# A change to a kernel

A Trainium2 kernel in raw Bass. Each change is traced through the code before it is run; then its result is given, and at the end why.

## The inputs

From the reference program:

~~~python
kernel_name = 'mk_gnn_ffn_d1_gnn_r32_958f5f'
~~~

The reference program's inputs, by name, type and shape:

~~~text
x: float32 [3125, 256]
src: int32 [50000]
dst: int32 [50000]
edge_attr_5: float32 [50000, 5]
node_type_19: int32 [3125]
L0_gnn_Wk: float32 [19, 256, 192]
L0_gnn_bk: float32 [19, 192]
L0_gnn_Wq: float32 [19, 256, 192]
L0_gnn_bq: float32 [19, 192]
L0_gnn_Wv: float32 [19, 256, 192]
L0_gnn_bv: float32 [19, 192]
L0_gnn_Wa: float32 [19, 512, 256]
L0_gnn_ba: float32 [19, 256]
L0_gnn_gamma: float32 [19, 256]
L0_gnn_beta: float32 [19, 256]
L0_gnn_w_time: float32 [32]
L0_gnn_b_time: float32 [32]
L0_ffn_gate_w: float32 [256, 16]
L0_ffn_gate_b: float32 [16]
L0_ffn_w1: float32 [16, 256, 512]
L0_ffn_b1: float32 [16, 512]
L0_ffn_w2: float32 [16, 512, 256]
L0_ffn_b2: float32 [16, 256]
L0_ffn_gamma: float32 [256]
L0_ffn_beta: float32 [256]
~~~

## The kernel

This version passes the check below. Parts that the changes do not touch are left out, as marked.

~~~python
from contextlib import ExitStack
import concourse.bass as bass
from concourse import mybir
P = 128
F32 = mybir.dt.float32
BF16 = mybir.dt.bfloat16
I32 = mybir.dt.int32
ALU = mybir.AluOpType
ACT = mybir.ActivationFunctionType
AX_X = mybir.AxisListType.X
RMAX = bass.bass_isa.ReduceOp.max
NODES = 3125
EDGES = 50000
TILES = -(-NODES // P)
TYPES = 19
IN = 256
KC = IN // P
PROJ = 192
TD = 32
HEADS = 4
DK = 56
HD = HEADS * DK
HEAD_SCALE = 1.0 / 56.0 ** 0.5
EPS = 1e-5
WCOLS = 2 * PROJ + DK
ROW = 2 * HD
# ... lines 27 to 29 left out
EC = 400
HG = 20
C = 4
BLOCKS = 2 * TILES
WIN = 8
WCOL = WIN * C
GMAX = -(-(2 * EDGES // C + BLOCKS + 4 * WIN) // 16) * 16
UNITS = EC // 4
PAD_SLOT = 1.3e7
ROUND = 1.5 * 2.0 ** 23
# ... lines 40 to 46 stand in the diff
EW = KC * FF + FC * IN + FC
class Chain:
    def __init__(self, eng, sem):
        self.eng, self.sem, self.base, self.n = eng, sem, 0, 0
# ... lines 51 to 58 stand in the diff
    def at(self, base):
        self.base, self.n = base, 0
def build(nc, cst, ids, attr, x, types, Wk, Wv, Wq, bk, bv, bq, Wa, ba, gb, wt, bt,
          gate_w, gate_b, ew, b2, fgb, out):
    with ExitStack() as ctx:
        def sb(name, shape, dt=F32):
# ... lines 65 to 76 stand in the diff
        fills_i = sb("fills_i", [P, 4], I32)
# ... lines 78 to 91 stand in the diff
            def __init__(self, at=0):
                self.at = at
            def take(self, *shape, dt=F32):
                n = 1
                for s in shape:
                    n *= s
                words = n if dt != BF16 else (n + 1) // 2
                v = arena[:, self.at:self.at + words]
                self.at += words
                assert self.at <= ARENA, self.at
                if dt != F32:
                    v = v.bitcast(dt)
                if len(shape) == 2:
                    v = v.rearrange("p (a b) -> p a b", a=shape[0])
                elif len(shape) == 3:
                    v = v.rearrange("p (a b c) -> p a b c", a=shape[0], b=shape[1])
                elif len(shape) == 4:
                    v = v.rearrange("p (a b c d) -> p a b c d", a=shape[0], b=shape[1], c=shape[2])
                return v
        bank = [ctx.enter_context(nc.psum_tensor(f"bank{i}", [P, 512], F32)) for i in range(8)]
        s1 = Arena()
        ids_i = s1.take(2, EC, dt=I32)
        tmp_i = s1.take(2, EC, dt=I32)
        idf = s1.take(2, EC)
# ... lines 116 to 122 stand in the diff
        identb = s1.take(P, dt=BF16)
        lohs = s1.take(2, 4, 2, dt=BF16)
        oht = s1.take(2, 4, P)
        junk = s1.take(4, P)
        ohhf = s1.take(4, TILES)
        selp = s1.take(4, 2, TILES)
        selv = s1.take(4, 2)
        rank = s1.take(4)
        rtot = s1.take(4)
        rank_i = s1.take(4, dt=I32)
        quad_i = s1.take(4, dt=I32)
        quad = s1.take(4)
# ... lines 135 to 141 stand in the diff
        maxdeg = s1.take(TILES)
        chunks_i = s1.take(TILES, dt=I32)
        chunks = s1.take(TILES)
        startf = s1.take(BLOCKS + 1)
        fillf = s1.take(4)
        at_hist = s1.at
# ... lines 148 to 156 left out
        bq_rest = s2.take(PROJ - DK)
        xt = s2.take(KC, P)
        xtile = s2.take(2, IN)
        oh_type = s2.take(P)
        kvt = s2.take(ROW)
# ... lines 162 to 184 stand in the diff
        at_b = s4.at
        w_low = s4.take(TYPES, IN)
        xm4 = arena[:, at_b:at_b + TYPES * IN].rearrange("p (t k n) -> p t k n", t=TYPES, k=KC)
        b_out = s4.take(IN)
# ... lines 189 to 213 left out
        gb16 = s5.take(EXPERTS)
        b2_sb = s5.take(IN)
        gt_sb = s5.take(P)
        gstat = s5.take(EXPERTS)
# ... lines 218 to 230 stand in the diff
        def chunk_range(eng, b):
            lo = eng.value_load(start_i[0:1, bass.ds(b, 1)], min_val=0, max_val=GMAX - 64)
            hi = eng.value_load(start_i[0:1, bass.ds(b + 1, 1)], min_val=1, max_val=GMAX - 48)
            return lo, hi
        def chunk_total(eng):
            return eng.value_load(start_i[0:1, BLOCKS:BLOCKS + 1], min_val=BLOCKS, max_val=GMAX - 48)
        def flat(ap):
            return ap.rearrange("p o n -> p (o n)")
        @block.sync
        def _(sp):
            sp.dma_start(con[:, :], cst).then_inc(S["s_con"], 16)
# ... lines 242 to 245 left out
            for k in range(2):
                sp.dma_start(kv[0:1, HD * k:HD * k + HD], zero[0:1, 0:HD]).then_inc(S["s_kvz"], 16)
            for l in range(2):
                sp.wait_ge(S["s_start"], l + 1)
                lo = sp.value_load(fills_i[0:1, 2 * l:2 * l + 1], min_val=0, max_val=GMAX // 16 - 1)
                hi = sp.value_load(fills_i[0:1, 2 * l + 1:2 * l + 2], min_val=1, max_val=GMAX // 16)
                with sp.Fori(lo, hi, 1) as i:
                    sp.dma_start(ell_fill[bass.ds(i, 1), :, :].rearrange("o p w -> (o p) w"),
                                 zero[:, :]).then_inc(S["s_fill"], 16)
            sp.wait_ge(S["s_slot"], 2 * UNITS)
            sp.wait_ge(s_sc[0], 64 * UNITS)
            sp.wait_ge(s_sc[1], 64 * UNITS)
            for k in range(KC):
                sp.dma_start(w_kvq[:, k, :, 0:PROJ], Wk[:, k, :, :]).then_inc(S["s_w"], 16)
                sp.dma_start(w_kvq[:, k, :, PROJ:2 * PROJ], Wv[:, k, :, :]).then_inc(S["s_w"], 16)
                sp.dma_start(w_kvq[:, k, :, 2 * PROJ:WCOLS], Wq[:, k, :, 0:DK]).then_inc(S["s_w"], 16)
                sp.dma_start(q_rest[:, k, :, :], Wq[:, k, :, DK:PROJ]).then_inc(S["s_w"], 16)
            sp.dma_start(b_kvq[0:TYPES, 0:PROJ], bk).then_inc(S["s_w"], 16)
            sp.dma_start(b_kvq[0:TYPES, PROJ:2 * PROJ], bv).then_inc(S["s_w"], 16)
            sp.dma_start(b_kvq[0:TYPES, 2 * PROJ:WCOLS], bq[:, 0:DK]).then_inc(S["s_w"], 16)
            sp.dma_start(bq_rest[0:TYPES, :], bq[:, DK:PROJ]).then_inc(S["s_w"], 16)
            sp.dma_start(typrow_i, types.to_broadcast([P, TILES * P])).then_inc(S["s_typ"], 16)
            with sp.Fori(0, TILES, 1) as t:
                row = sp.snap(t * P + 1)
                sp.wait_ge(S["s_kout"], 3 * t + 3)
                sp.dma_start(kv[bass.ds(row, P), :], kvt).then_inc(S["s_kvw"], 16)
            sp.wait_ge(S["s_kvw"], 16 * TILES)
            total = chunk_total(sp)
            sp.dma_start(wtb[:, 0, :], wt.to_broadcast([P, TD])).then_inc(S["s_wt"], 16)
            sp.dma_start(wtb[:, 1, :], bt.to_broadcast([P, TD])).then_inc(S["s_wt"], 16)
# ... lines 276 to 297 stand in the diff
                    sp.wait_ge(S["s_w4m"], 1)
                sp.dma_start(w_low, Wa[:, KC + k, :, :]).then_inc(s_w4[k], 16)
            sp.dma_start(b_out[0:TYPES, :], ba).then_inc(S["s_gb"], 16)
            sp.dma_start(gb_sb[0:TYPES, :], gb).then_inc(S["s_gb"], 16)
            sp.dma_start(typrow4_i, types.to_broadcast([P, TILES * P])).then_inc(S["s_typ4"], 16)
# ... lines 303 to 308 left out
            sp.dma_start(fgb_sb, fgb.to_broadcast([P, 2 * IN])).then_inc(S["s_w5"], 16)
# ... lines 310 to 323 left out
        def _(pool):
            pool.memset(dummy[:, :], 0.0).then_inc(S["s_hold"], 1)
            def hold(n):
                pool.wait_ge(S["s_hold"], n)
                pool.tensor_tensor(dummy[:, 0:1], dummy[:, 1:2], dummy[:, 2:3], ALU.add).then_inc(S["s_hold"], 1)
            for l in range(2):
# ... lines 330 to 332 left out
                hi = pool.value_load(fills_i[0:1, 2 * l + 1:2 * l + 2], min_val=1, max_val=GMAX // 16)
                pool.wait_ge(S["s_fill"], 16 * hi)
                hold(1 + l * (UNITS + 1))
                with pool.Fori(0, UNITS // 2, 1) as i:
                    for b in range(2):
                        pool.wait_ge(S["s_slot"], 2 * i + b + 1 + l * UNITS)
                        hold(2 * i + b + 2 + l * (UNITS + 1))
                        for c in range(4):
                            pool.indirect_dma_start(
                                out=ell, out_offset=bass.IndirectOffsetOnAxis(ap=slot[:, b, c:c + 1], axis=0),
                                in_=stage[:, b, c, :], in_offset=None, bounds_check=GMAX * C * P - 1,
                                oob_is_err=False).then_inc(s_sc[b], 16)
            total = chunk_total(pool)
# ... lines 346 to 371 stand in the diff
            act.wait_ge(S["s_attr"], 16)
            for l in range(2):
                for k, src in enumerate((0, 1 + l, 2 - l)):
                    act.activation(pay[:, l, :, 1 + k:2 + k], attr_sb[:, :, src:src + 1], ACT.Ln, bias=1.0)\
# ... lines 376 to 386 left out
            def typed_in(t, first=False):
# ... lines 388 to 390 left out
                act.copy(xt, bank[2][:, 0:IN].rearrange("p (k n) -> p k n", k=KC)).then_inc(S["s_xt"], 1)
            def kv_out(t, first=False):
                act.wait_ge(S["s_kmm"], TYPES * (t + 1))
                if not first:
                    act.wait_ge(S["s_kvw"], 16 * t)
                act.copy(kvt[:, 0:PROJ], bank[3][:, 0:PROJ]).then_inc(S["s_kout"], 1)
                act.copy(kvt[:, HD:HD + PROJ], bank[3][:, PROJ:2 * PROJ]).then_inc(S["s_kout"], 1)
                act.copy(flat(qs[:, bass.ds(t, 1), :]), bank[3][:, 2 * PROJ:WCOLS]).then_inc(S["s_kout"], 1)
            typed_in(0, True)
            typed_in(1)
            kv_out(0, True)
            with act.Fori(1, TILES - 1, 1) as t:
# ... lines 403 to 429 stand in the diff
                    act.wait_ge(S["s_m4"], TYPES * t)
                act.copy(xt4, bank[2][:, 0:IN].rearrange("p (k n) -> p k n", k=KC)).then_inc(S["s_xt4"], 1)
            typed_in4(0, True)
            with act.Fori(1, TILES, 1) as t:
# ... lines 434 to 437 left out
            def turned5(t, b):
                act.wait_ge(S["s_tp5"], t + 1)
                src = bank[b][:, 0:IN].rearrange("p (k n) -> p k n", k=KC)
                act.copy(tt5[:, b, :, :], src)
                act.copy(xn2t[:, :, bass.ds(t * P, P)], src).then_inc(S["s_t5"], 1)
# ... lines 443 to 447 left out
            act.activation(top[:, 3, :], top[:, 2, :], ACT.Exp).then_inc(S["s_e5d"], 1)
            with act.Fori(0, TILES, 1) as t:
                act.wait_ge(S["s_gtp"], t + 1)
                act.copy(gt_sb[0:EXPERTS, :], bank[2][0:EXPERTS, 0:P]).then_inc(S["s_gt"], 1)
            def relu(e, b, gi, first=False):
                it = (2 * e + b) * NG + gi
                hb = (b * NG + gi) % 2
                for f in range(FC):
                    for hh in range(2):
# ... lines 457 to 459 left out
                        act.activation(ht[:, hb, f, hh * HALF:(hh + 1) * HALF], bank[2 * (f % 2) + hh][:, 0:HALF],
                                       ACT.Relu, bias=wexp[:, b, EW - FC + f:EW - FC + f + 1]).then_inc(S["s_relu"], 1)
# ... lines 462 to 471 left out
        def _(pe):
            def counts(n, b, l, first=False):
# ... lines 474 to 476 left out
                for c in range(HG):
                    last = pe.matmul(bank[b][:, c * TILES:(c + 1) * TILES], ohl[:, b, c, :],
                                     ohh[:, b, c, 0:TILES], start=True, stop=True)
                last.then_inc(S["s_hps"], 1)
            def places(i, b, l):
# ... lines 482 to 486 left out
                for c in range(4):
                    pe.matmul(bank[4 + b][:, c * P:(c + 1) * P], lohs[:, b, c, 0:1].to_broadcast([P, P]),
                              identb, start=True, stop=False)
                    last = pe.matmul(bank[4 + b][:, c * P:(c + 1) * P], lohs[:, b, c, 1:2].to_broadcast([P, P]),
                                     identb, start=False, stop=True)
                last.then_inc(S["s_copy"], 1)
                pe.wait_ge(S["s_oht"], n)
                for c in range(4):
                    pe.matmul(bank[6 + b][:, (2 * c) * TILES:(2 * c + 1) * TILES], oht[:, b, c, :],
                              flat(excl[:, bass.ds((2 * i + b) * 4 + c, 1), :]), start=True, stop=True)
                    last = pe.matmul(bank[6 + b][:, (2 * c + 1) * TILES:(2 * c + 2) * TILES], oht[:, b, c, :],
                                     base, start=True, stop=True)
                last.then_inc(S["s_pg"], 1)
# ... lines 500 to 508 left out
            def turn(t, b, first=False):
# ... lines 510 to 512 left out
                for k in range(KC):
                    last = pe.transpose(bank[2][:, k * P:(k + 1) * P], xtile[:, b, k * P:(k + 1) * P], ident)
                last.then_inc(S["s_tp"], 1)
            def typed(t, first=False):
                pe.wait_ge(S["s_ohty"], t + 1)
# ... lines 518 to 520 left out
                for y in range(TYPES):
                    pe.wait_ge(S["s_mask"], TYPES * t + y + 1)
                    for k in range(KC):
                        last = pe.matmul(bank[3][:, 0:WCOLS], xm[:, y, k, :], w_kvq[:, k, y, :], start=False,
                                         stop=(y == TYPES - 1 and k == KC - 1))
                    last.then_inc(S["s_kmm"], 1)
# ... lines 527 to 529 left out
            with pe.Fori(0, (TILES - 3) // 2, 1) as i:
                for b in range(2):
                    turn(2 * i + b + 2, b)
                    typed(2 * i + b + 1)
# ... lines 534 to 551 stand in the diff
                    pe.wait_ge(S["s_xt4"], t)
                for k in range(KC):
                    last = pe.transpose(bank[2][:, k * P:(k + 1) * P], xtile4[:, b, k * P:(k + 1) * P], ident)
                last.then_inc(S["s_tp4"], 1)
            def typed4(t, first=False):
# ... lines 557 to 560 left out
                for y in range(TYPES):
                    pe.wait_ge(S["s_m4"], TYPES * t + y + 1)
                    for k in range(KC):
                        last = pe.matmul(bank[3][:, 0:IN], xm4[:, y, k, :], w_out[:, k, y, :], start=False,
                                         stop=(y == TYPES - 1 and k == KC - 1))
                    last.then_inc(S["s_mm4"], 1)
# ... lines 567 to 581 left out
            def turn5(t, b):
                pe.wait_ge(S["s_x5"], t + 1)
                for k in range(KC):
                    last = pe.transpose(bank[b][:, k * P:(k + 1) * P], xt5[:, b, k * P:(k + 1) * P], ident)
                last.then_inc(S["s_tp5"], 1)
# ... lines 587 to 605 left out
            def hidden(e, b, gi, first=False):
# ... lines 607 to 609 left out
                for f in range(FC):
                    for hh in range(2):
                        if not first or f > 1:
                            pe.wait_ge(S["s_relu"], it * FC * 2 + f * 2 + hh - 3)
                        for k in range(KC):
                            last = pe.matmul(bank[2 * (f % 2) + hh][:, 0:HALF],
# ... lines 616 to 618 left out
                        last.then_inc(S["s_hp"], 1)
            def outs(e, b, gi, first=False):
# ... lines 621 to 623 left out
                for ti in range(TPG):
# ... lines 625 to 629 left out
                    for f in range(FC):
                        last = pe.matmul(place, ht[:, hb, f, ti * P:(ti + 1) * P],
                                         wexp[:, b, KC * FF + f * IN:KC * FF + (f + 1) * IN],
                                         start=(f == 0), stop=(f == FC - 1))
                    last.then_inc(S["s_op"], 1)
# ... lines 635 to 649 left out
        def _(dve):
            ch = Chain(dve, S["s_dve"])
            dve.memset(zero[:, :], 0.0).then_inc(S["s_zero"], 1)
# ... lines 653 to 657 left out
            ch.mark(dve.tensor_copy(idf, ids_i))
            ch.link(dve.tensor_scalar(tmp_i, ids_i, P - 1, None, ALU.bitwise_and))
            ch.link(dve.tensor_copy(lof, tmp_i))
            ch.mark(dve.tensor_copy(lohb[:, :, :, 0], lof))
            ch.link(dve.tensor_scalar(tmp_i, ids_i, 7, None, ALU.logical_shift_right))
            ch.link(dve.tensor_copy(hif, tmp_i))
# ... lines 664 to 669 stand in the diff
                    dve.wait_ge(S["s_hps"], n - 1 + l * GROUPS)
                at = bass.ds(n * HG, HG)
                dve.tensor_tensor(ohl[:, b, :, :], iota.unsqueeze(1).to_broadcast([P, HG, P]),
                                  lof[:, l, at].unsqueeze(2).to_broadcast([P, HG, P]), ALU.is_equal)
                dve.tensor_tensor(ohh[:, b, :, 0:TILES], iota[:, 0:TILES].unsqueeze(1).to_broadcast([P, HG, TILES]),
                                  hif[:, l, at].unsqueeze(2).to_broadcast([P, HG, TILES]), ALU.is_equal)\
# ... lines 676 to 678 left out
            def slots(u, b, l, first=False):
# ... lines 680 to 682 left out
                dve.tensor_scalar(oht[:, b, :, :], bank[2 + b][:, :].rearrange("p (c n) -> p c n", c=4), pidx, None,
                                  ALU.is_equal).then_inc(S["s_oht"], 1)
                for c in range(4):
                    ins = dve.scalar_tensor_tensor(junk[:, c, :], bank[4 + b][:, c * P:(c + 1) * P],
# ... lines 687 to 707 left out
                if not first:
                    dve.wait_ge(s_sc[b], 64 * ((u + l * UNITS) // 2))
# ... lines 710 to 779 left out
            with dve.Fori(0, TILES, 1) as t:
                dve.bn_stats(flat(stats[:, bass.ds(t, 1), :]), flat(xn[:, bass.ds(t, 1), :])).then_inc(S["s_dvs"], 1)
# ... lines 782 to 793 left out
            def tile_in(t, b, first=False):
# ... lines 795 to 797 left out
                dve.tensor_scalar(xtile[:, b, :], tl, mean[:, bass.ds(t, 1)], rstd[:, bass.ds(t, 1)],
                                  ALU.subtract, ALU.mult).then_inc(S["s_xtile"], 1)
                dve.wait_ge(S["s_xtile"], t + 1)
                dve.tensor_scalar(tl, xtile[:, b, :], 0.0, None, ALU.add).then_inc(S["s_xn"], 1)
            def masks(t, first=False):
                if not first:
                    dve.wait_ge(S["s_kmm"], TYPES * (t - 1) + 1)
                dve.tensor_scalar(oh_type[0:TYPES, :], typrow[0:TYPES, bass.ds(t * P, P)], pidx[0:TYPES, :], None,
                                  ALU.is_equal).then_inc(S["s_ohty"], 1)
# ... lines 807 to 822 left out
            masks(TILES - 1)
            dve.wait_ge(S["s_kvw"], 16 * TILES)
            dve.wait_ge(S["s_xn"], TILES)
# ... lines 826 to 921 stand in the diff
            ch.wait()
            ch.link(dve.reciprocal(inv, inv))
            for k in range(KC):
# ... lines 925 to 929 left out
            def tile_in4(t, b, first=False):
                if not first:
                    dve.wait_ge(S["s_tp4"], t - 1)
                for l in range(2):
                    blk = bass.ds(t + l * TILES, 1)
# ... lines 935 to 937 left out
                c4.wait()
                c4.link(dve.tensor_tensor(xtile4[:, b, 0:HD], part[:, 0, :], part[:, 1, :], ALU.add))
                dve.tensor_tensor(xtile4[:, b, HD:IN], flat(esum[:, bass.ds(t, 1), :]),
                                  flat(esum[:, bass.ds(t + TILES, 1), :]), ALU.add).then_inc(S["s_x4"], 1)
            def one_hot4(t):
                dve.tensor_scalar(oh_type4[0:TYPES, :], typrow4[0:TYPES, bass.ds(t * P, P)], pidx[0:TYPES, :], None,
                                  ALU.is_equal).then_inc(S["s_oht4"], 1)
# ... lines 945 to 955 left out
            def residual4(t):
# ... lines 957 to 960 left out
                dve.bn_stats(flat(stats[:, bass.ds(t, 1), :]), tl).then_inc(S["s_bn"], 1)
# ... lines 962 to 1037 left out
            dve.tensor_tensor(top[:, 2, :], top[:, 1, :], top[:, 0, :], ALU.subtract).then_inc(S["s_e5"], 1)
# ... lines 1039 to 1045 left out
            def bias5(t, first=False):
                if not first:
                    dve.wait_ge(S["s_mo"], t)
                dve.tensor_scalar(gstat, flat(gate[:, bass.ds(t, 1), :]), 0.0, None, ALU.add).then_inc(S["s_gst"], 1)
# ... lines 1050 to 1067 left out
            with dve.Fori(0, TILES, 1) as t:
                dve.bn_stats(flat(stats[:, bass.ds(t, 1), :]), flat(moe[:, bass.ds(t, 1), :])).then_inc(S["s_bn"], 1)
# ... lines 1070 to 1078 left out
def kernel(x, src, dst, edge_attr_5, node_type_19, L0_gnn_Wk, L0_gnn_bk, L0_gnn_Wq, L0_gnn_bq, L0_gnn_Wv, L0_gnn_bv,
           L0_gnn_Wa, L0_gnn_ba, L0_gnn_gamma, L0_gnn_beta, L0_gnn_w_time, L0_gnn_b_time, L0_ffn_gate_w,
           L0_ffn_gate_b, L0_ffn_w1, L0_ffn_b1, L0_ffn_w2, L0_ffn_b2, L0_ffn_gamma, L0_ffn_beta):
    import numpy as np
    import concourse.bacc as bacc
    from concourse import mybir as mb
    from concourse.bass_utils import run_bass_kernel_spmd as run
    def rows_first(a, *shape):
# ... lines 1087 to 1093 stand in the diff
    attr = edge(edge_attr_5, 0).reshape(P, EC, 5)
    pad_n = TILES * P - NODES
    xp = np.concatenate([np.asarray(x), np.zeros((pad_n, IN), f32)])
    types = np.concatenate([np.asarray(node_type_19), np.zeros(pad_n, np.int32)])[None]
    by_type = lambda w: np.asarray(w).reshape(TYPES, -1, P, w.shape[-1]).transpose(2, 1, 0, 3)
    w1 = np.asarray(L0_ffn_w1).reshape(EXPERTS, KC, P, FF).transpose(0, 2, 1, 3).reshape(EXPERTS, P, KC * FF)
    w2 = np.asarray(L0_ffn_w2).reshape(EXPERTS, FC, P, IN).transpose(0, 2, 1, 3).reshape(EXPERTS, P, FC * IN)
    b1 = np.asarray(L0_ffn_b1).reshape(EXPERTS, FC, P).transpose(0, 2, 1)
    ins = dict(
        cst=cst, ids=ids, attr=attr, x=xp, types=types, Wk=by_type(L0_gnn_Wk), Wv=by_type(L0_gnn_Wv),
# ... lines 1104 to 1119 left out
~~~

## The check

Each version is built for the chip and then run in the instruction-level simulator with its race detector on. The run must end, and the outputs must be finite and agree with the reference within bounds. A version can fail by a data race, a semaphore race, a deadlock, NaN or inf, wrong values, a read of memory that it has not written, or a refusal by the build. The simulator fills memory that was never written with NaN and refuses most reads of bytes that still belong to an earlier tile. The race detector takes semaphore waits and drains, with what follows from them, as order. Queue order serves between TensorE's matmuls and transposes, except in the row-tile case below; on another engine it does not order a compute instruction's write after an earlier compute instruction's read, whatever the distance. It also counts as data races, when nothing orders them, two engines on one PSUM bank and 32-partition quadrant, reads included; two matmuls from different row tiles of one tiling mode into one bank and quadrant; and two Pool instructions in which different Q7 cores both read or both write the same 16 partitions, the cores being counted from each operand's start partition. A wait on an engine's compute instruction covers its earlier compute instructions. Most reads of SBUF or PSUM bytes last written under another tensor's name are refused, padding included.

## Change 1, to the kernel above

~~~diff
--- before.py
+++ after.py
@@ -40,7 +40,13 @@
 TWO_PI = 6.283185307179586
 PEN = -1e30
 MINIT = -1e20
-PVW = HEADS * (DK + 1) + TD
+SUMW = HEADS * (DK + 1)
+PVW = SUMW + TD
+PAY = 5
+PCOL = 2 * C
+PW = 3 * TD
+AHEAD = WIN // 2 + 2
+RING = 4
 TPG = 5
 NG = TILES // TPG
 HALF = TPG * P // 2
@@ -51,8 +57,8 @@
     def mark(self, ins):
         ins.then_inc(self.sem, 1)
         self.n += 1
-    def wait(self):
-        self.eng.wait_ge(self.sem, self.base + self.n)
+    def wait(self, n=None):
+        self.eng.wait_ge(self.sem, self.base + (self.n if n is None else n))
     def link(self, ins):
         self.mark(ins)
         self.wait()
@@ -65,12 +71,13 @@
             return ctx.enter_context(nc.sbuf_tensor(name, shape, dt))
         def sem(name):
             return ctx.enter_context(nc.semaphore(name))
-        ell = nc.dram_tensor("ell", [GMAX * C * P, 4], F32, kind="Internal").ap()
+        ell = nc.dram_tensor("ell", [GMAX * C * P, PAY], F32, kind="Internal").ap()
         kv = nc.dram_tensor("kv", [TILES * P + 1, ROW], F32, kind="Internal").ap()
         ell_fill = ell.rearrange("(n p r) w -> n p (r w)", p=P, r=16 * C)
         ell_win = ell.rearrange("(n i p c) w -> n p i (c w)", i=WIN, p=P, c=C)
-        con = sb("con", [P, 3 * P + 1])
+        con = sb("con", [P, 3 * P + 1 + 4 * PCOL])
         ident, iota, tri, pidx = con[:, 0:P], con[:, P:2 * P], con[:, 2 * P:3 * P], con[:, 3 * P:3 * P + 1]
+        embsel = con[:, 3 * P + 1:]
         xn = sb("xn", [P, TILES, IN])
         qs = sb("qs", [P, TILES, DK])
         start_i = sb("start_i", [P, BLOCKS + 1], I32)
@@ -78,14 +85,15 @@
         stats = sb("stats", [P, TILES, 6])
         lnv = sb("lnv", [P, 6, TILES])
         mean, rstd = lnv[:, 0, :], lnv[:, 5, :]
-        acc = sb("acc", [P, BLOCKS, HEADS, DK + 1])
-        esum = sb("esum", [P, BLOCKS, TD])
-        zero = sb("zero", [P, 256])
+        acc_all = sb("acc", [P, BLOCKS, PVW])
+        acc = acc_all[:, :, 0:SUMW].rearrange("p b (h d) -> p b h d", h=HEADS)
+        esum = acc_all[:, :, SUMW:PVW]
+        zero = sb("zero", [P, 16 * C * PAY])
         dummy = sb("hold_in", [P, 4])
         init_done = sb("init_done", [P, 1])
         ones = sb("ones", [P, TILES])
         ones_row = sb("ones_row", [1, P])
-        accflat = acc[:, :, :, :].rearrange("p a b c -> p (a b c)")
+        accflat = acc_all[:, :, :].rearrange("p a b -> p (a b)")
         ARENA = 26600
         arena = sb("arena", [P, ARENA])
         class Arena:
@@ -116,7 +124,7 @@
         hif = s1.take(2, EC)
         lohb = s1.take(2, EC, 2, dt=BF16)
         lof = s1.take(2, EC)
-        pay = s1.take(2, EC, 4)
+        pay = s1.take(2, EC, PAY)
         pay_i = pay.bitcast(I32)
         ohl = s1.take(2, HG, P, dt=BF16)
         ohh = s1.take(2, HG, TILES + 1, dt=BF16)
@@ -135,7 +143,7 @@
         padp = s1.take(4)
         slotf = s1.take(4)
         slot = s1.take(2, 4, dt=I32)
-        stage = s1.take(2, 4, 4)
+        stage = s1.take(2, 4, PAY)
         stage_i = stage.bitcast(I32)
         base = s1.take(TILES)
         deg = s1.take(TILES)
@@ -162,23 +170,24 @@
         typrow = accflat[:, 0:TILES * P]
         typrow_i = typrow.bitcast(I32)
         s3 = Arena()
-        payw = s3.take(2 * WCOL, 4)
+        payw = s3.take(RING * WCOL, PAY)
         payw_i = payw.bitcast(I32)
         emb = s3.take(2 * WCOL, 3, TD)
-        rnd = s3.take(WCOL, 3, TD)
-        valid = s3.take(2 * WCOL)
+        piece = s3.take(P)
+        piecet = s3.take(P)
+        rnd = s3.take(2, C * PW)
+        embw = s3.take(PCOL, 3, TD)
+        embb = s3.take(PCOL, 3, TD)
         penal = s3.take(2 * WCOL)
-        idx = [s3.take(C, dt=I32) for _ in range(2)]
-        rows = [s3.take(C, ROW) for _ in range(2)]
+        roundc = s3.take(1)
+        idx = [s3.take(C, dt=I32) for _ in range(4)]
+        rows = s3.take(4 * C, ROW)
         qe = s3.take(C, DK)
         prod = s3.take(C, HEADS, DK)
-        att = s3.take(C, HEADS)
-        cmax = s3.take(HEADS)
-        mrun = s3.take(HEADS)
-        mnew = s3.take(HEADS)
+        att = [s3.take(C + 1, HEADS) for _ in range(2)]
         ex = [s3.take(C + 1, HEADS) for _ in range(2)]
-        pe_ = [s3.take(C + 1, HEADS) for _ in range(2)]
-        pv = [s3.take(C, PVW) for _ in range(2)]
+        pv = [s3.take(C + 1, SUMW) for _ in range(2)]
+        pvh = [v.rearrange("p c (h d) -> p c h d", h=HEADS) for v in pv]
         wtb = s3.take(2, TD)
         s4 = Arena()
         w_out = s4.take(KC, TYPES, IN)
@@ -218,13 +227,14 @@
         fgb_sb = s5.take(2 * IN)
         names = """s_con s_ids s_attr s_x s_wt s_w s_typ s_out s_dve s_ln s_sq s_zero s_oh s_hps s_hcp s_deg s_mdeg
             s_start s_rows s_copy s_oht s_pg s_slot s_hold s_fill s_kvz s_log s_xtile s_tp s_xt s_mask s_kmm s_kout
-            s_kvw s_ohty s_payw s_idx s_gap0 s_gap1 s_ang s_dvw s_emb s_ex s_pe s_pvd s_dv3 s_pa0 s_pa1 s_g0 s_g1
+            s_kvw s_ohty s_payw s_idx s_gap s_ang s_dvw s_emb s_ex s_pe s_pvd s_dv3 s_pa0 s_pa1 s_g0 s_g1 s_g2 s_g3 s_pvc s_ptp s_ptc s_pang s_rnd s_pen
             s_pool3 s_sc0 s_sc1 s_agg s_init s_dvf s_dvs s_xn
             s_last s_w40 s_w41 s_w4m s_gb s_typ4 s_x4 s_tp4 s_xt4 s_m4 s_mm4 s_y4 s_oht4
             s_bn s_xraw s_gbp s_z4 s_x5 s_tp5 s_t5 s_w5 s_gps s_lg s_xn2 s_e5 s_e5d s_gst s_gtp
             s_gt s_b2p s_hp s_relu s_op s_acc5 s_we0 s_we1 s_o5 s_dv4 s_mo""".split()
         S = {n: sem(n) for n in names}
-        s_g, s_gap, s_pa, s_sc = ([S[f"{n}{i}"] for i in range(2)] for n in ("s_g", "s_gap", "s_pa", "s_sc"))
+        s_pa, s_sc = ([S[f"{n}{i}"] for i in range(2)] for n in ("s_pa", "s_sc"))
+        s_g = [S[f"s_g{i}"] for i in range(4)]
         s_we, s_w4 = [S["s_we0"], S["s_we1"]], [S["s_w40"], S["s_w41"]]
         block = ctx.enter_context(nc.Block())
         GROUPS = EC // HG
@@ -276,22 +286,24 @@
             def window(w, at):
                 sp.dma_start(payw[:, at, :].rearrange("p (i c) w -> p i (c w)", c=C),
                              ell_win[w, :, :, :].rearrange("o p i w -> (o p) i w")).then_inc(S["s_payw"], 16)
-            window(slice(0, 1), slice(0, WCOL))
-            sp.wait_ge(S["s_payw"], 16)
-            window(slice(1, 2), slice(WCOL, 2 * WCOL))
-            angles_done, indices_done, loaded = (sp.alloc_register(n) for n in ("ang", "ind", "load"))
-            with sp.Fori(2, (total - 1) // WIN + 2, 1) as w:
-                at, w_at = sp.snap((w % 2) * WCOL), sp.snap(w)
-                sp.reg_mov(angles_done, w - 1)
-                sp.reg_mov(indices_done, WIN * (w - 1))
+            for w in range(RING - 1):
+                if w:
+                    sp.wait_ge(S["s_payw"], 16 * w)
+                window(slice(w, w + 1), slice(w * WCOL, (w + 1) * WCOL))
+            pieces_done, indices_done, loaded = (sp.alloc_register(n) for n in ("pieces", "indices", "loaded"))
+            with sp.Fori(RING - 1, (total - 1) // WIN + 3, 1) as w:
+                at, w_at = sp.snap((w % RING) * WCOL), sp.snap(w)
+                sp.reg_mov(pieces_done, (WIN // 2) * (w - RING + 2))
+                sp.reg_mov(indices_done, WIN * (w - RING + 2))
                 sp.reg_mov(loaded, 16 * w)
-                sp.wait_ge(S["s_ang"], angles_done)
+                sp.wait_ge(S["s_pvc"], pieces_done)
+                sp.wait_ge(S["s_pen"], pieces_done)
                 sp.wait_ge(S["s_idx"], indices_done)
                 sp.wait_ge(S["s_payw"], loaded)
                 window(bass.ds(w_at, 1), bass.ds(at, WCOL))
             sp.wait_ge(S["s_last"], 1)
             sp.wait_ge(S["s_pool3"], 1)
-            sp.wait_ge(S["s_payw"], 16 * ((total + WIN - 1) // WIN + 1))
+            sp.wait_ge(S["s_payw"], 16 * ((total + WIN - 1) // WIN + 2))
             for k in range(KC):
                 sp.dma_start(w_out[:, k, :, :], Wa[:, k, :, :]).then_inc(s_w4[k], 16)
                 if k:
@@ -346,26 +358,29 @@
             pool.wait_ge(S["s_kvw"], 16 * TILES)
             pool.wait_ge(S["s_kvz"], 32)
             HELD = 1 + 2 * (UNITS + 1)
-            def gather(g, b):
+            def gather(g, j):
                 pool.wait_ge(S["s_payw"], 16 * (g // WIN + 1))
-                pool.tensor_copy(idx[b], payw_i[:, bass.ds((g % (2 * WIN)) * C, C), 0:1]
+                pool.tensor_copy(idx[j], payw_i[:, bass.ds((g % (RING * WIN)) * C, C), 0:1]
                                  .rearrange("p c o -> p (c o)")).then_inc(S["s_idx"], 1)
                 pool.wait_ge(S["s_idx"], g + 1)
                 hold(g + HELD)
                 for c in range(C):
                     pool.indirect_dma_start(
-                        out=rows[b][:, c, :], out_offset=None, in_=kv,
-                        in_offset=bass.IndirectOffsetOnAxis(ap=idx[b][:, c:c + 1], axis=0)).then_inc(s_g[b], 16)
-            for b in range(2):
-                gather(b, b)
-            with pool.Fori(1, (total + 1) // 2, 1) as h:
-                for b in range(2):
-                    pool.wait_ge(S["s_pvd"], 2 * h + b - 1)
-                    pool.wait_ge(s_g[b], 16 * C * h)
-                    gather(2 * h + b, b)
-            for b in range(2):
-                pool.wait_ge(s_g[b], 16 * C * ((total + 1) // 2))
-            hold(HELD + 2 * ((total + 1) // 2))
+                        out=rows[:, j * C + c, :], out_offset=None, in_=kv,
+                        in_offset=bass.IndirectOffsetOnAxis(ap=idx[j][:, c:c + 1], axis=0)).then_inc(s_g[j], 16)
+            for j in range(4):
+                if j == 3:
+                    pool.wait_ge(S["s_pvd"], 1)
+                gather(j, j)
+            rounds = (total + 5) // 4
+            with pool.Fori(1, rounds, 1) as h:
+                for j in range(4):
+                    pool.wait_ge(S["s_pvd"], 4 * h + j - 2)
+                    pool.wait_ge(s_g[j], 16 * C * h)
+                    gather(4 * h + j, j)
+            for j in range(4):
+                pool.wait_ge(s_g[j], 16 * C * rounds)
+            hold(HELD + 4 * rounds)
             pool.memset(dummy[:, 3:4], 0.0).then_inc(S["s_pool3"], 1)
         @block.scalar
         def _(act):
@@ -403,27 +418,67 @@
                 typed_in(t + 1)
                 kv_out(t)
             kv_out(TILES - 1)
-            def cosines(w, at):
-                act.wait_ge(S["s_ang"], w + 1)
+            def piece_in(i):
+                act.wait_ge(S["s_payw"], 16 * (i // (WIN // 2) + 1))
+                if not (isinstance(i, int) and i == 0):
+                    act.wait_ge(S["s_ptp"], i)
+                act.copy(piece[:, 0:PCOL * PAY], payw[:, bass.ds((i % (RING * WIN // 2)) * PCOL, PCOL), :]
+                         .rearrange("p c w -> p (c w)")).then_inc(S["s_pvc"], 1)
+            def piece_turned(i):
+                act.wait_ge(S["s_ptp"], i + 1)
+                if not (isinstance(i, int) and i == 0):
+                    act.wait_ge(S["s_pang"], i)
+                act.copy(piecet[0:PCOL * PAY, :], bank[2][0:PCOL * PAY, 0:P]).then_inc(S["s_ptc"], 1)
+            def rounded(i):
+                act.wait_ge(S["s_pang"], i + 1)
+                if not (isinstance(i, int) and i == 0):
+                    act.wait_ge(S["s_ang"], i)
+                act.activation(rnd[:, 0, :], bank[3][:, 0:C * PW], ACT.Identity, bias=roundc)
+                act.activation(rnd[:, 1, :], bank[4][:, 0:C * PW], ACT.Identity, bias=roundc).then_inc(S["s_rnd"], 1)
+            def cosines(w):
+                act.wait_ge(S["s_ang"], (WIN // 2) * (w + 1))
+                at = bass.ds((w % 2) * WCOL, WCOL)
                 act.activation(emb[:, at, :, :], emb[:, at, :, :], ACT.Sin, scale=-TWO_PI).then_inc(S["s_emb"], 1)
-            def attend(g, b):
-                act.wait_ge(s_g[b], 16 * C * (g // 2 + 1))
+            def embed_rows(g, j):
+                act.wait_ge(s_g[j], 16 * C * (g // 4 + 1))
                 act.wait_ge(S["s_emb"], g // WIN + 1)
                 src = emb[:, bass.ds((g % (2 * WIN)) * C, C), 1, :]
                 for k in range(2):
-                    act.copy(rows[b][:, :, HD * k + PROJ:HD * k + HD], src).then_inc(s_gap[b], 1)
-                act.wait_ge(S["s_ex"], g + 1)
-                act.activation(pe_[b], ex[b], ACT.Exp, scale=HEAD_SCALE).then_inc(S["s_pe"], 1)
-            cosines(0, slice(0, WCOL))
-            with act.Fori(0, BLOCKS, 1) as blk:
-                lo, hi = chunk_range(act, blk)
-                with act.Fori(lo, hi, 1) as g:
-                    with act.If(g % 2 == 0):
+                    act.copy(rows[:, j * C:(j + 1) * C, HD * k + PROJ:HD * k + HD], src).then_inc(S["s_gap"], 1)
+            def exponentials(g, b):
+                act.wait_ge(S["s_ex"], g + 2)
+                act.activation(pvh[b][:, :, :, DK], ex[b], ACT.Exp, scale=HEAD_SCALE).then_inc(S["s_pe"], 1)
+            def attend(g, j):
+                exponentials(g, j % 2)
+                embed_rows(g + 2, (j + 2) % 4)
+                if j % 2 == 0:
+                    piece_in(g // 2 + AHEAD + 2)
+                else:
+                    piece_turned(g // 2 + AHEAD + 2)
+                    rounded(g // 2 + AHEAD + 1)
+            act.wait_ge(S["s_init"], 1)
+            for i in range(AHEAD + 2):
+                piece_in(i)
+                piece_turned(i)
+                if i < AHEAD + 1:
+                    rounded(i)
+            cosines(0)
+            embed_rows(0, 0)
+            embed_rows(1, 1)
+            total = chunk_total(act)
+            with act.Fori(0, total, 1) as g:
+                with act.If(g % 2 == 0):
+                    with act.If(g % 4 == 0):
                         attend(g, 0)
                     with act.Else():
+                        attend(g, 2)
+                    with act.If(g % WIN == 2):
+                        cosines((g + 2 * AHEAD) // WIN)
+                with act.Else():
+                    with act.If(g % 4 == 1):
                         attend(g, 1)
-                    with act.If(g % WIN == WIN // 2):
-                        cosines(g // WIN + 1, bass.ds(((g // WIN + 1) % 2) * WCOL, WCOL))
+                    with act.Else():
+                        attend(g, 3)
             def typed_in4(t, first=False):
                 act.wait_ge(S["s_tp4"], t + 1)
                 if not first:
@@ -534,18 +589,41 @@
             turn(TILES - 1, (TILES - 1) % 2)
             typed(TILES - 2)
             typed(TILES - 1)
+            def piece_turn(i):
+                pe.wait_ge(S["s_pvc"], i + 1)
+                if not (isinstance(i, int) and i == 0):
+                    pe.wait_ge(S["s_ptc"], i)
+                pe.transpose(bank[2][:, 0:P], piece, ident).then_inc(S["s_ptp"], 1)
+            def piece_angles(i):
+                pe.wait_ge(S["s_ptc"], i + 1)
+                if not (isinstance(i, int) and i == 0):
+                    pe.wait_ge(S["s_ang"], i)
+                for k in range(2):
+                    last = pe.matmul(bank[3 + k][:, 0:C * PW], piecet[0:PCOL * PAY, :],
+                                     embw[0:PCOL * PAY, k * C:(k + 1) * C, :, :].rearrange("p c k d -> p (c k d)"),
+                                     start=True, stop=True)
+                last.then_inc(S["s_pang"], 1)
             def chunk(g, b):
-                pe.wait_ge(S["s_pvd"], g + 1)
+                pe.wait_ge(S["s_pvd"], g + 2)
                 for c in range(C):
-                    last = pe.matmul(bank[b][:, 0:PVW], ident, pv[b][:, c, :], start=(c == 0), stop=(c == C - 1))
+                    pe.matmul(bank[b][:, 0:SUMW], ident, pv[b][:, c, :], start=(c == 0), stop=(c == C - 1))
+                for c in range(C):
+                    last = pe.matmul(bank[b][:, SUMW:PVW], ident,
+                                     flat(emb[:, bass.ds((g % (2 * WIN)) * C + c, 1), 0, :]),
+                                     start=(c == 0), stop=(c == C - 1))
                 last.then_inc(s_pa[b], 1)
             total = chunk_total(pe)
             pe.wait_ge(S["s_init"], 1)
+            for i in range(AHEAD + 2):
+                piece_turn(i)
+                piece_angles(i)
             with pe.Fori(0, total, 1) as g:
                 with pe.If(g % 2 == 0):
                     chunk(g, 0)
+                    piece_turn(g // 2 + AHEAD + 2)
                 with pe.Else():
                     chunk(g, 1)
+                    piece_angles(g // 2 + AHEAD + 2)
             def turn4(t, b, first=False):
                 pe.wait_ge(S["s_x4"], t + 1)
                 if not first:
@@ -664,6 +742,7 @@
             ch.mark(dve.tensor_scalar(lohb[:, :, :, 1], hif, float(P), None, ALU.mult))
             for l in range(2):
                 ch.mark(dve.tensor_scalar(pay_i[:, l, :, 0], ids_i[:, 1 - l, :], 1.0, None, ALU.add))
+                ch.mark(dve.memset(pay[:, l, :, PAY - 1], 1.0))
             ch.wait()
             def one_hots(n, b, l, first=False):
                 if not first:
@@ -826,96 +905,129 @@
             dve.wait_ge(S["s_wt"], 32)
             ch.mark(dve.memset(acc[:, :, :, :], 0.0))
             ch.mark(dve.memset(esum[:, :, :], 0.0))
-            ch.mark(dve.memset(pe_[1], 1.0))
+            ch.mark(dve.memset(rows[:, 3 * C:4 * C, :], 0.0))
+            ch.mark(dve.memset(roundc, ROUND))
+            ch.mark(dve.memset(piece, 0.0))
+            for b in range(2):
+                ch.mark(dve.memset(pv[b], 0.0))
             ch.mark(dve.tensor_scalar(wtb[:, 1, :], wtb[:, 1, :], TWO_PI / 4, None, ALU.add))
             ch.wait()
-            ch.mark(dve.tensor_scalar(wtb, wtb, 1.0 / TWO_PI, None, ALU.mult))
-            dve.memset(bank[1][:, :], 0.0).then_inc(s_pa[1], 1)
-            dve.wait_ge(s_pa[1], 1)
-            ch.link(dve.memset(mrun, MINIT))
+            for b in range(2):
+                ch.mark(dve.memset(pvh[b][:, C, :, DK], 1.0))
+            ch.link(dve.tensor_scalar(wtb, wtb, 1.0 / TWO_PI, None, ALU.mult))
+            for k, emb_part in enumerate((embw, embb)):
+                sel = (embsel[:, 0:3 * PCOL].rearrange("p (c k) -> p c k", c=PCOL) if k == 0
+                       else embsel[:, 3 * PCOL:4 * PCOL].unsqueeze(2).to_broadcast([P, PCOL, 3]))
+                ch.mark(dve.tensor_tensor(emb_part, sel.unsqueeze(3).to_broadcast([P, PCOL, 3, TD]),
+                                          wtb[:, k, :].unsqueeze(1).unsqueeze(1).to_broadcast([P, PCOL, 3, TD]),
+                                          ALU.mult))
+            ch.wait()
+            ch.link(dve.tensor_tensor(embw, embw, embb, ALU.add))
+            for b in range(2):
+                dve.memset(bank[b][:, :], 0.0).then_inc(s_pa[b], 1)
+                dve.wait_ge(s_pa[b], 1)
+            dve.memset(ex[0], 0.0).then_inc(S["s_ex"], 1)
+            dve.wait_ge(S["s_ex"], 1)
             dve.memset(init_done[:, :], 0.0).then_inc(S["s_init"], 1)
-            def angles(w, at):
-                dve.wait_ge(S["s_payw"], 16 * (w + 1))
-                em = emb[:, at, :, :]
-                shape = [P, WCOL, 3, TD]
-                dve.tensor_scalar(valid[:, at], payw_i[:, at, 0], 0.0, None, ALU.is_gt)
-                dve.tensor_scalar(penal[:, at], payw_i[:, at, 0], 0.0, PEN, ALU.is_equal, ALU.mult)
-                dve.tensor_tensor(em, payw[:, at, 1:4].unsqueeze(3).to_broadcast(shape),
-                                  wtb[:, 0, :].unsqueeze(1).unsqueeze(1).to_broadcast(shape), ALU.mult)\
-                    .then_inc(S["s_dvw"], 1)
-                dve.wait_ge(S["s_dvw"], 3 * w + 1)
-                dve.tensor_tensor(em, em, wtb[:, 1, :].unsqueeze(1).unsqueeze(1).to_broadcast(shape), ALU.add)\
-                    .then_inc(S["s_dvw"], 1)
-                dve.wait_ge(S["s_dvw"], 3 * w + 2)
-                dve.tensor_scalar(rnd, em, ROUND, ROUND, ALU.add, ALU.subtract).then_inc(S["s_dvw"], 1)
-                dve.wait_ge(S["s_dvw"], 3 * w + 3)
-                dve.tensor_tensor(em, rnd, em, ALU.subtract).then_inc(S["s_ang"], 1)
+            def angles(i):
+                at = bass.ds((i % WIN) * PCOL, PCOL)
+                dve.wait_ge(S["s_rnd"], i + 1)
+                if not (isinstance(i, int) and i == 0):
+                    dve.wait_ge(S["s_pen"], i)
+                dve.tensor_scalar(penal[:, at], payw_i[:, bass.ds((i % (RING * WIN // 2)) * PCOL, PCOL), 0], 0.0, PEN,
+                                  ALU.is_equal, ALU.mult).then_inc(S["s_pen"], 1)
+                for k in range(2):
+                    ins = dve.scalar_tensor_tensor(
+                        emb[:, bass.ds((i % WIN) * PCOL + k * C, C), :, :].rearrange("p c k d -> p (c k d)"),
+                        rnd[:, k, :], ROUND, bank[3 + k][:, 0:C * PW], ALU.subtract, ALU.subtract)
+                ins.then_inc(S["s_ang"], 1)
             def fold(prev, b):
-                tot = acc[:, bass.ds(prev, 1), :, :].rearrange("p o h d -> p (o h) d")
-                es = flat(esum[:, bass.ds(prev, 1), :])
-                c3.link(dve.tensor_tensor(tot, tot, pe_[b][:, C, :].unsqueeze(2).to_broadcast([P, HEADS, DK + 1]),
-                                          ALU.mult))
-                c3.mark(dve.tensor_tensor(tot, tot, bank[b][:, 0:PVW - TD].rearrange("p (h d) -> p h d", h=HEADS),
-                                          ALU.add))
-                c3.mark(dve.tensor_tensor(es, es, bank[b][:, PVW - TD:PVW], ALU.add))
-            def chunk(g, b, tile, prev):
+                c3.link(scale(prev, b))
+                c3.mark(add(prev, b))
+            def scale(prev, b):
+                tot = acc_all[:, bass.ds(prev, 1), 0:SUMW].rearrange("p o (h d) -> p (o h) d", h=HEADS)
+                return dve.tensor_tensor(tot, tot, pvh[b][:, C, :, DK].unsqueeze(2).to_broadcast([P, HEADS, DK + 1]),
+                                         ALU.mult)
+            def add(prev, b):
+                tot = flat(acc_all[:, bass.ds(prev, 1), :])
+                return dve.tensor_tensor(tot, tot, bank[b][:, 0:PVW], ALU.add)
+            def chunk(g, b, own, prev2):
                 at = bass.ds((g % (2 * WIN)) * C, C)
-                own = flat(qs[:, bass.ds(tile, 1), :])
                 dve.wait_ge(S["s_emb"], g // WIN + 1)
-                c3.mark(dve.tensor_scalar(qe[:, :, 0:DK - TD], own[:, 0:DK - TD].unsqueeze(1).to_broadcast([P, C, DK - TD]),
-                                          0.0, None, ALU.add))
-                c3.link(dve.tensor_tensor(qe[:, :, DK - TD:DK], emb[:, at, 2, :],
+                c3.mark(dve.tensor_tensor(qe[:, :, DK - TD:DK], emb[:, at, 2, :],
                                           own[:, DK - TD:DK].unsqueeze(1).to_broadcast([P, C, TD]), ALU.add))
-                dve.wait_ge(s_gap[b], 2 * (g // 2) + 2)
-                keys = rows[b][:, :, 0:HD].rearrange("p c (h d) -> p c h d", h=HEADS)
-                vals = rows[b][:, :, HD:ROW].rearrange("p c (h d) -> p c h d", h=HEADS)
-                c3.link(dve.tensor_tensor(prod, keys, qe.unsqueeze(2).to_broadcast([P, C, HEADS, DK]), ALU.mult))
-                c3.link(dve.tensor_reduce(att, prod, AX_X, ALU.add))
-                c3.link(dve.tensor_tensor(att, att, penal[:, at].unsqueeze(2).to_broadcast([P, C, HEADS]), ALU.add))
-                c3.link(dve.tensor_reduce(cmax, att.rearrange("p c h -> p h c"), AX_X, ALU.max))
-                c3.link(dve.tensor_tensor(mnew, mrun, cmax, ALU.max))
-                c3.mark(dve.tensor_tensor(ex[b][:, 0:C, :], att, mnew.unsqueeze(1).to_broadcast([P, C, HEADS]),
-                                          ALU.subtract))
-                dve.tensor_tensor(ex[b][:, C, :], mrun, mnew, ALU.subtract).then_inc(S["s_ex"], 1)
+                dve.wait_ge(s_pa[b], g // 2 + 1)
+                c3.mark(scale(prev2, b))
+                c3.wait(1)
+                dve.wait_ge(S["s_gap"], 2 * g + 2)
+                keys = rows[:, bass.ds((g % 4) * C, C), 0:HD].rearrange("p c (h d) -> p c h d", h=HEADS)
+                c3.mark(dve.tensor_tensor(prod, keys, qe.unsqueeze(2).to_broadcast([P, C, HEADS, DK]), ALU.mult))
+                c3.wait(2)
+                c3.mark(add(prev2, b))
+                c3.wait(3)
                 dve.wait_ge(S["s_ex"], g + 1)
-                c3.mark(dve.tensor_copy(mrun, mnew))
-                dve.wait_ge(s_pa[1 - b], g // 2 + 1)
-                fold(prev, 1 - b)
+                c3.mark(dve.tensor_reduce(att[b][:, 0:C, :], prod, AX_X, ALU.add))
+                values_before(g, 1 - b)
+                c3.wait(5)
+                c3.mark(dve.tensor_tensor(att[b][:, 0:C, :], att[b][:, 0:C, :],
+                                          penal[:, at].unsqueeze(2).to_broadcast([P, C, HEADS]), ALU.add))
+                if b == 0:
+                    angles(g // 2 + AHEAD)
+                c3.wait(6)
+                c3.link(dve.tensor_reduce(att[1 - b][:, C, :], att[b].rearrange("p c h -> p h c"), AX_X, ALU.max))
+                dve.tensor_tensor(ex[b], att[b], att[1 - b][:, C, :].unsqueeze(1).to_broadcast([P, C + 1, HEADS]),
+                                  ALU.subtract).then_inc(S["s_ex"], 1)
+            def values_before(g, b):
                 dve.wait_ge(S["s_pe"], g + 1)
-                w3 = pv[b][:, :, 0:PVW - TD].rearrange("p c (h d) -> p c h d", h=HEADS)
-                c3.mark(dve.tensor_tensor(w3[:, :, :, 0:DK], vals, pe_[b][:, 0:C, :].unsqueeze(3)
-                                          .to_broadcast([P, C, HEADS, DK]), ALU.mult))
-                c3.mark(dve.tensor_copy(w3[:, :, :, DK], pe_[b][:, 0:C, :]))
-                dve.tensor_tensor(pv[b][:, :, PVW - TD:PVW], emb[:, at, 0, :],
-                                  valid[:, at].unsqueeze(2).to_broadcast([P, C, TD]), ALU.mult).then_inc(S["s_pvd"], 1)
+                vals = rows[:, bass.ds(((g + 3) % 4) * C, C), HD:ROW].rearrange("p c (h d) -> p c h d", h=HEADS)
+                dve.tensor_tensor(pvh[b][:, 0:C, :, 0:DK], vals, pvh[b][:, 0:C, :, DK].unsqueeze(3)
+                                  .to_broadcast([P, C, HEADS, DK]), ALU.mult).then_inc(S["s_pvd"], 1)
             c3 = Chain(dve, S["s_dv3"])
-            PER = 14
+            PER = 7
+            for i in range(AHEAD):
+                angles(i)
+            dve.memset(ex[1], 0.0).then_inc(S["s_pe"], 1)
             total = chunk_total(dve)
-            prev_reg = dve.alloc_register("prev_block")
-            dve.reg_mov(prev_reg, 0)
-            angles(0, slice(0, WCOL))
+            before, before2 = (dve.alloc_register(n) for n in ("block_before", "block_before2"))
+            dve.reg_mov(before, 0)
+            dve.reg_mov(before2, 0)
             with dve.Fori(0, 2, 1) as l:
                 with dve.Fori(0, TILES, 1) as tile:
                     blk = l * TILES + tile
                     lo, hi = chunk_range(dve, blk)
-                    dve.memset(mrun, MINIT).then_inc(S["s_dv3"], 1)
+                    own = flat(qs[:, bass.ds(tile, 1), :])
+                    dve.wait_ge(S["s_ex"], lo + 1)
+                    c3.at(lo * PER + blk * 3)
+                    for b in range(2):
+                        c3.mark(dve.memset(att[b][:, C, :], MINIT))
+                    c3.mark(dve.tensor_scalar(qe[:, :, 0:DK - TD], own[:, 0:DK - TD].unsqueeze(1)
+                                              .to_broadcast([P, C, DK - TD]), 0.0, None, ALU.add))
                     with dve.Fori(lo, hi, 1) as g:
-                        with dve.If(g % WIN == 1):
-                            dve.wait_ge(S["s_pvd"], g)
-                            angles(g // WIN + 1, bass.ds(((g // WIN + 1) % 2) * WCOL, WCOL))
-                        prev = dve.snap(prev_reg, min_val=0, max_val=BLOCKS - 1)
+                        prev2 = dve.snap(before2, min_val=0, max_val=BLOCKS - 1)
                         for b in range(2):
                             with (dve.Else() if b else dve.If(g % 2 == 0)):
-                                c3.at(g * PER + blk + 1)
-                                chunk(g, b, tile, prev)
+                                c3.at(g * PER + (blk + 1) * 3)
+                                chunk(g, b, own, prev2)
                                 assert c3.n == PER, c3.n
-                        dve.reg_mov(prev_reg, blk)
+                        dve.reg_mov(before2, before)
+                        dve.reg_mov(before, blk)
+            prev2 = dve.snap(before2, min_val=0, max_val=BLOCKS - 1)
             for b in range(2):
-                with (dve.Else() if b else dve.If(total % 2 == 1)):
+                with (dve.Else() if b else dve.If(total % 2 == 0)):
+                    c3.at(total * PER + BLOCKS * 3)
                     dve.wait_ge(s_pa[b], total // 2 + 1)
-                    c3.at(total * PER + BLOCKS)
-                    fold(BLOCKS - 1, b)
-            dve.wait_ge(S["s_dv3"], total * PER + BLOCKS + 3)
+                    fold(prev2, b)
+                    values_before(total, 1 - b)
+                    dve.wait_ge(s_pa[1 - b], (total + 1) // 2 + 1)
+                    c3.wait()
+                    fold(BLOCKS - 1, 1 - b)
+            dve.memset(ex[1], 0.0).then_inc(S["s_pvd"], 4)
+            dve.wait_ge(S["s_gap"], 2 * total + 4)
+            dve.wait_ge(S["s_emb"], (total + 5) // WIN + 1)
+            dve.wait_ge(S["s_ptp"], (total + 1) // 2 + AHEAD + 2)
+            dve.wait_ge(S["s_pang"], total // 2 + AHEAD + 2)
+            dve.wait_ge(S["s_rnd"], total // 2 + AHEAD + 1)
+            dve.wait_ge(S["s_dv3"], total * PER + BLOCKS * 3 + 4)
             dve.wait_ge(S["s_pool3"], 1)
             ch.mark(dve.tensor_scalar(inv, acc[:, :, :, DK], 1e-16, None, ALU.add))
             dve.memset(init_done[:, :], 0.0).then_inc(S["s_last"], 1)
@@ -1087,7 +1199,9 @@
         return a
     f32 = np.float32
     a = np.arange(P)
-    cst = np.concatenate([np.eye(P), np.broadcast_to(a, (P, P)), (a[None, :] < a[:, None]), a[:, None]], 1).astype(f32)
+    r, c, k = a[:, None, None], np.arange(PCOL)[None, :, None], np.arange(3)[None, None, :]
+    emb_sel = np.concatenate([(r == c * PAY + k + 1).reshape(P, -1), (r == c * PAY + PAY - 1).reshape(P, -1)], 1)
+    cst = np.concatenate([np.eye(P), np.broadcast_to(a, (P, P)), (a[None, :] < a[:, None]), a[:, None], emb_sel], 1).astype(f32)
     pad_e = P * EC - EDGES
     edge = lambda v, fill: np.concatenate([np.asarray(v), np.full((pad_e,) + v.shape[1:], fill, np.asarray(v).dtype)])
     ids = np.stack([edge(dst, 4095).reshape(P, EC), edge(src, 4095).reshape(P, EC)], 1)
~~~

### Trace

1. Hunks in order.
- Constants: SUMW=228, PVW=260, PAY=5, PCOL=8, PW=96, AHEAD=6, RING=4. `Chain.wait` takes n.
- `ell` rows become 5 words, `con` gains 32 columns, `acc` and `esum` become views of `acc_all`, and `zero` becomes 320 wide.
- `pay` and `stage` gain a word. Arena s3 is relaid: 4 windows of `payw`, 4 slots of `rows`, plus `piece`, `piecet`, `rnd`, `embw`, `att`, `pv`.
- Semaphores s_g2, s_g3, s_pvc, s_ptp, s_ptc, s_pang, s_rnd, s_pen are added, and s_gap becomes one.
- sp: the window ring. Pool: 4-slot gathers. Act: pieces, rounding, embed, exp. PE: transpose to bank 2, angles to banks 3 and 4, sums to banks 0 and 1.
- DVE: a validity column, new setup, a pipelined chunk and a new tail. Host: `emb_sel`.

2. Space and shapes. s3 adds up to 640+6144+256+768+1536+64+1+16+7168+224+896+80+2280+64 = 20137 words, under 26600. s1 grows by about 800 for `pay`; its total includes left-out lines and cannot be formed. `ell_fill` rows are 16*4*5=320, equal to `zero`. Bank 3 and bank 4 take 384 columns and bank b takes 260, all within 512.

3. Are the angles the same values? Row c*5+k+1 of `embw` carries w and row c*5+4 carries the bias, so a piece gives t*w + valid*b. A padded slot gives 0, and sin 0 = 0, which replaces `valid`. The integer id column multiplies zero rows and is finite. Act forms x+ROUND, and DVE forms (that-ROUND)-x, the old `rnd - em`. The value is kept.

4. Window ring. Window w waits for s_pvc and s_pen at 4(w-2) and s_idx at 8(w-2), beyond what reuse of slot w-4 needs. `piece_in(4w)` runs at g=8w-16, after DVE chunk 8w-16. The load needs angles 4w-9 (chunk 8w-30) and gather 8w-17 (s_pvd 8w-19), both reached. The last piece is in window g//8+2 with g even at most total-1; windows up to (total-1)//8+2 are loaded. Whether the fill reaches that extra window stands in left-out lines.

5. Gathers. gather(g) waits for s_pvd g-2, set by `values_before(g-3)`, the last reader of chunk g-4's rows. Slot 3 starts as zeros, is read by `values_before(0)`, and gather(3) waits for s_pvd 1. Near the end, gather(total+4) could meet act's `embed_rows(total)`. The tail's `values_before(total)` waits for s_pe total+1, and exp(total-1) follows that embed on act, so the +4 on s_pvd comes after it. The rest of the slots are not reached.

6. Softmax chain. At g: mark 1 is qe, 2 scale, 3 prod, 4 add, 5 reduce, 6 penalty, 7 max; n=7 matches PER. `c3.wait(1)` guards prod, wait(2) add, wait(3) reduce, wait(5) penalty, wait(6) max. A block adds 3 marks, and the base for chunk 0 is 3. Row C of `att[b]` holds the old maximum and `att[1-b]` receives the new one; s_ex >= g+1 covers the earlier ex that reads it. Writing `ex[b]` follows s_pe >= g+1, past exp(g-2). `scale(prev2, b)` sees chunk g-2's factor, because exp(g) waits for s_ex g+2.

7. Banks 0 and 1. PE chunk(g) waits for s_pvd g+2, issued in DVE chunk g+1 after `add` read bank b in chunk g. `add` follows s_pa[b] >= g//2+1, so PE has finished g-2. The second group's start clears bits only, as the Trainium skill's PSUM page states, and the first group is already complete, so its 228 columns remain.

8. Banks 2, 3, 4. Act reads bank 2 between s_ptp and s_ptc. Act reads banks 3 and 4 after s_pang, DVE after s_rnd, and PE rewrites after s_ang. No two engines meet.

9. `emb` reuse. angles(i) at g=2i-12 overwrites chunks g-4 and g-3. PE is past g-2 by s_pa[0], act's embeds are past g by s_gap, and DVE's reads are covered by c3 waits. cosines(w) at g=8w-6 waits for s_ang 4w+4, reached in chunk 8w-6.

10. Start-up. Act turns pieces 0 to 7 and rounds 0 to 6; DVE folds 0 to 5. PE `piece_angles(6)` needs s_ang 6, which is there. `piece_angles(7)` needs 7, from DVE chunk 0, which needs act's cosines(0) and embed_rows(0), the pre-incremented s_pa, s_pe and s_ex, and s_rnd 7. It starts.

11. Tail counts. s_gap 2*total+4, s_emb (total+5)//8+1, s_ptp (total+1)//2+8, s_pang total//2+8 and s_rnd total//2+7 equal the increments if every call runs. Does each run? At odd g PE waits for s_ang >= g//2+8. DVE gives 6+(total+1)//2. For total=2m+1 the last odd g=2m-1 needs m+7, and m+7 is given. For total=2m it needs m+7 but only m+6 arrive: `piece_angles` would hang, and DVE with it at the s_pang wait.

12. So an even total deadlocks. Total is a sum of per-tile chunk counts from the drawn graph, computed in left-out lines; its parity cannot be read. With degrees near 16 and C=4, tiles need about 7 chunks each, with a few 8s, so either parity is plausible.

13. Views and phase change. `esum[:, ds, :]` flattened merges a size-1 axis of stride 260, as the old `payw_i[..., 0:1]` merge did with a size-1 axis. Act and PE start on s_init, after DVE waited for s_kvw. Pool's rows over the old `w_kvq` follow s_kvw, which comes after DVE's last masks and PE's last `typed`. `pv`, `piece` and slot 3 are memset before use.

14. Weighing. Every steady-state access closes, and the start counts fit. The riskiest new access is angles(i) over `emb`, closed by `dve.wait_ge(s_pa[b], g // 2 + 1)` with s_gap. The one real weakness is the last `piece_angles` when total is even, which would be a deadlock. For an odd total nothing printed stops the run. All other end counts are exact for both parities. The forecast leans narrowly to a pass, with deadlock as the rival.

Verdict before the run: it passes the check (chance of passing: 58 in 100).

### Result

The version deadlocked.

~~~text
DeadlockException: Deadlock detected!
simulate(): machine quiescent with 14 timeline(s) still parked — deadlock:
  The program has branches, so an instruction said to be still to come may never run.
  Core 0: PE is stuck at I-2903 (Matmult, kernel.py:602): s_ang (Sem138) is 185 and must be >= 186. Everything found on this core that adds to it has run; DVE I-6830 (TensorScalarPtr, kernel.py:940) is the last in program order.
  Core 0: PL is stuck at I-8224 (EventSemaphore, just after kernel.py:384): barrier_Pool_Activation_PE_DVE_SP_gather (Sem96) is 0 and must be >= 4. DVE I-8219 (Drain) would add 1, but comes 450 instructions after I-7089, where DVE is stuck; 3 more instructions would add to it.
  Core 0: ACT is stuck at I-1172 (TensorCopy, kernel.py:486): s_tp4 (Sem172) is 0 and must be >= 1. PE I-2911 (Matmult, kernel.py:632) would add 1, but comes 7 instructions after I-2903, where PE is stuck; 4 more instructions would add to it.
  Core 0: DVE is stuck at I-7089 (RegisterAlu, just before kernel.py:1032): s_pang (Sem154) is 186 and must be >= 187. PE I-2904 (Matmult, kernel.py:602) adds 1 on each pass of its loop, and PE is stuck in that loop at I-2903.
  Core 0: SP is stuck at I-219 (EventSemaphore, just before kernel.py:308): s_last (Sem165) is 0 and must be >= 1. DVE I-7098 (Memset, kernel.py:
~~~

## Trying a fix

Steps 11 and 12 found this fault. `s_ang` 185 against 186 gives m=179 and total=358: PE's last `piece_angles(186)` lacks `angles(185)`, so DVE's later `s_pang` wait sees 186, not 187. An even total must supply that missing call in the tail.

~~~diff
--- before.py
+++ after.py
@@ -1019,4 +1019,6 @@
                     fold(prev2, b)
                     values_before(total, 1 - b)
+                    if b == 0:
+                        angles(total // 2 + AHEAD)
                     dve.wait_ge(s_pa[1 - b], (total + 1) // 2 + 1)
                     c3.wait()
~~~

For total 358 the tail runs `angles(185)` once `s_rnd` is 186, which act's `rounded(185)` gives without it. `s_ang` reaches 186, PE finishes and `s_pang` reaches 187. The overwritten `emb` chunks 354 and 355 are free, since `s_pa[0]` was waited for; `c3` is not counted up. The odd branch already balances. The risk left is a race or wrong value in the phases after the tail, which the hang hid, so a pass is likely. Chance of passing: 80 in 100.

The patched version passed the check.

The run confirms the count: with `angles(total // 2 + AHEAD)` in the even branch, the run ends and the check passes. It exercised only the even branch at total 358, and the patched version was not run on a chip. The patch cures the fault and gives up nothing of the change; no chunk uses the extra angles. Skipping PE's last unused `piece_angles`, with the tail's `s_pang` count lowered to match, would be another place to mend.

## Why change 1 failed

The rule comes from the code: a wait for a count needs that many increments from instructions that do not themselves depend on the wait. The Trainium skill's page on debugging hangs names unsatisfiable semaphore waits as a usual cause, so a chip would hang too (not run). Before the change DVE formed the angles without PE, at `g % WIN == 1`, and act's `cosines` for the same window came later, at `g % WIN == WIN // 2`, so no wait for `s_ang` ran past its last increment.

The trace in hindsight. Step 11 found the fault exactly. The false turn is in step 14. Step 12 rightly said that an even total deadlocks and that the parity cannot be read from the printed code, but step 14 then let the forecast "lean narrowly to a pass", although no argument had been offered in favour of an odd total.

The printed code also shows that both parities are meant to work: the tail has `dve.If(total % 2 == 0)` and an `Else`. Its even branch folds and calls `values_before`, but supplies no `angles`, while PE's prologue runs `range(AHEAD + 2)` pieces against DVE's `range(AHEAD)`. Step 12's own estimate of about 7 chunks with a few of 8 over 50 blocks fits the total of 358 but could not settle the parity.

The end counts of `s_ptp` and `s_rnd` in step 11, recounted for this total, hold: 187 and 186 are reached.

To carry over. When a change makes one engine run ahead of another in a loop split by parity, count every producer's increments against the last wait for both an odd and an even trip count. A parity whose count comes out short deadlocks whenever it occurs, and a parity that cannot be read is no ground for forecasting a pass.
